# A change to a kernel

A Trainium2 kernel in raw Bass. Each change is traced through the code before it is run; then its result is given, and at the end why.

## The inputs

The reference program's inputs, by name, type and shape:

~~~text
x: float32 [100000, 128]
src: int32 [50000]
dst: int32 [50000]
edge_attr_20: float32 [50000, 20]
edge_weight: float32 [50000]
L0_gnn_W_conv0: float32 [128, 128]
L0_gnn_b_conv0: float32 [128]
L0_gnn_W_lin0: float32 [128, 128]
L0_gnn_b_lin0: float32 [128]
L0_gnn_W_conv1: float32 [128, 128]
L0_gnn_b_conv1: float32 [128]
L0_gnn_W_lin1: float32 [128, 128]
L0_gnn_b_lin1: float32 [128]
L1_gnn_W_in2f: float32 [128, 128]
L1_gnn_b_in2f: float32 [128]
L1_gnn_W_f1: float32 [128, 20]
L1_gnn_b_f1: float32 [128]
L1_gnn_W_f2: float32 [128, 128]
L1_gnn_b_f2: float32 [128]
L1_gnn_W_o1: float32 [128, 128]
L1_gnn_b_o1: float32 [128]
L1_gnn_W_o2: float32 [128, 128]
L1_gnn_b_o2: float32 [128]
L2_gnn_W: float32 [128, 128]
L2_gnn_b: float32 [128]
~~~

## The kernel

This version passes the check below. Parts that the changes do not touch are left out, as marked.

~~~python
from contextlib import ExitStack, contextmanager
import numpy as np
import concourse.bass as bass
from concourse import mybir
FP32, I32, BF16, F16 = mybir.dt.float32, mybir.dt.int32, mybir.dt.bfloat16, mybir.dt.float16
ALU, ACT, AX = mybir.AluOpType, mybir.ActivationFunctionType, mybir.AxisListType
P = 128
N, D = 100000, 128
E, R = 50000, 20
W = D + 4
AUX = D
J = 5
G = P * J
NG, NT = divmod(N, G)
EG, ET = divmod(E, G)
NTP, ETP = NT // J, ET // J
EPS = 1e-5
LOG2 = 0.6931471805599453
T = 4
STEPS = -(-N // (T * P))
B = 2
TILES, BLOCKS = STEPS * T, STEPS * B
# ... lines 23 to 28 left out
class Chain:
    def __init__(self, eng, sem, per_round=None):
        self.eng, self.sem, self.per_round, self.base, self.k = eng, sem, per_round, 0, 0
    def round(self, i):
        self.base, self.k = i * self.per_round, 0
    def __call__(self, ins):
        ins.then_inc(self.sem, 1)
        self.k += 1
        self.eng.wait_ge(self.sem, self.base + self.k)
    def end(self):
        assert self.k == self.per_round, (self.k, self.per_round)
def take(eng, sem, n):
    eng.wait_ge(sem, n)
    eng.nop().then_inc(sem, -n)
# ... lines 43 to 50 left out
class Kernel:
    def __init__(self, nc, ctx):
        self.nc, self.ctx, self.owned = nc, ctx, 0
    def sb(self, name, shape, dt=FP32):
        return self.ctx.enter_context(self.nc.sbuf_tensor(name, shape, dt))
    def ps(self, name, shape):
        return self.ctx.enter_context(self.nc.psum_tensor(name, shape, FP32))
    def sem(self, name):
        self.sems.append(self.pass_ctx.enter_context(self.nc.semaphore(name)))
        return self.sems[-1]
    def own(self, name, shape, dt=FP32):
        self.owned += 1
        return self.pass_ctx.enter_context(self.nc.sbuf_tensor(f"{name}_{self.owned}", shape, dt))
    def only(self, path):
        def part(program):
            def guarded(eng):
                if path is None:
                    return program(eng)
                at = ("sorted", "general").index(path)
# ... lines 70 to 73 left out
    def lasting_sem(self, name):
        return self.ctx.enter_context(self.nc.semaphore(name))
    @contextmanager
    def one_pass(self):
        self.sems = []
        with ExitStack() as self.pass_ctx:
            yield
            with self.nc.Block() as block:
                @block.gpsimd
                def _(pool):
                    for s in self.sems:
                        pool.sem_clear(s)
def load_constants(k, a):
# ... lines 87 to 89 left out
    rows = ["L0_gnn_b_conv0", "L0_gnn_b_lin0", "L0_gnn_b_conv1", "L0_gnn_b_lin1", "L1_gnn_b_in2f",
            "L1_gnn_b_f2", "L1_gnn_b_o1", "L1_gnn_b_o2", "L2_gnn_b"]
    k.ident, k.tri = k.sb("ident", [P, P]), k.sb("tri", [P, P])
    k.spare_i, k.spare = k.sb("spare_i", [P, 1], I32), k.sb("spare", [P, 1])
    k.eps, k.turn = k.sb("eps", [P, 1]), k.sb("turn", [P, 1])
    k.zeros = k.sb("zeros", [P, J, W])
    k.wt, k.bias = k.sb("wt", [P, len(mats), P]), k.sb("bias", [P, len(rows) + 2, D])
    k.f1, k.f1_t = k.sb("f1", [P, R]), k.sb("f1_t", [R, P])
    k.f1_bias = k.sb("f1_bias", [P, 1])
    k.o1_bias = k.sb("o1_bias", [P, 1])
    k.raw = k.own("raw", [P, len(mats), P])
    s_const, s_load, s_pe, s_sum = k.sem("s_const"), k.sem("s_load"), k.sem("s_pe"), k.sem("s_sum")
    psw = k.ps_a
    k.W = {m: k.wt[:, n, :] for n, m in enumerate(mats)}
    k.B = {m: k.bias[:, n, :] for n, m in enumerate(rows)}
    k.B["L0_0"], k.B["L0_1"] = k.bias[:, len(rows), :], k.bias[:, len(rows) + 1, :]
    n_mats = len(mats)
    with nc.Block() as block:
        @block.sync
        def _(sp):
            for n, m in enumerate(mats):
                sp.dma_start(k.raw[:, n, :], a[m]).then_inc(s_load, 16)
            for n, m in enumerate(rows):
                sp.dma_start(k.bias[:, n, :], a[m].rearrange("(o n) -> o n", o=1).to_broadcast([P, D])).then_inc(s_load, 16)
            sp.dma_start(k.f1[:, :], a["L1_gnn_W_f1"]).then_inc(s_load, 16)
            sp.dma_start(k.f1_bias[:, :], a["L1_gnn_b_f1"].rearrange("(n o) -> n o", o=1)).then_inc(s_load, 16)
            sp.dma_start(k.o1_bias[:, :], a["L1_gnn_b_o1"].rearrange("(n o) -> n o", o=1)).then_inc(s_load, 16)
        @block.gpsimd
        def _(pool):
            pool.memset(k.ident[:, :], 0.0).then_inc(s_const, 1)
            pool.memset(k.tri[:, :], 1.0).then_inc(s_const, 1)
            pool.memset(k.eps[:, :], EPS)
            pool.memset(k.zeros[:, :, :], 0.0)
            pool.iota(k.spare_i[:, :], [[0, 1]], base=N, channel_multiplier=1).then_inc(s_const, 1)
            pool.wait_ge(s_const, 3)
            pool.affine_select(out=k.ident[:, :], in_=k.ident[:, :], compare_op=ALU.not_equal, fill=1.0,
                               base=0, pattern=[[-1, P]], channel_multiplier=1).then_inc(s_const, 1)
            pool.affine_select(out=k.tri[:, :], in_=k.tri[:, :], compare_op=ALU.is_gt, fill=0.0,
                               base=0, pattern=[[-1, P]], channel_multiplier=1).then_inc(s_const, 1)
            pool.tensor_copy(k.spare[:, :], k.spare_i[:, :]).then_inc(s_const, 1)
        @block.tensor
        def _(pe):
            pe.wait_ge(s_const, 6)
            pe.wait_ge(s_load, 16 * (len(mats) + len(rows) + 3))
            for n in range(n_mats):
                if n:
                    pe.wait_ge(s_sum, n)
                nc.tensor.transpose(psw[:, 0, :], k.raw[:, n, :], k.ident[:, :]).then_inc(s_pe, 1)
            pe.wait_ge(s_sum, n_mats)
            nc.tensor.transpose(psw[0:R, 0, :], k.f1[:, :], k.ident[:, :]).then_inc(s_pe, 1)
        @block.vector
        def _(dve):
            for n in range(n_mats):
                dve.wait_ge(s_pe, n + 1)
                nc.vector.tensor_copy(k.wt[:, n, :], psw[:, 0, :]).then_inc(s_sum, 1)
            dve.wait_ge(s_pe, n_mats + 1)
            nc.vector.tensor_copy(k.f1_t[:, :], psw[0:R, 0, :]).then_inc(s_sum, 1)
            dve.wait_ge(s_load, 16 * (len(mats) + len(rows) + 3))
            for n in (0, 1):
                nc.vector.tensor_tensor(k.B[f"L0_{n}"], k.B[f"L0_gnn_b_conv{n}"], k.B[f"L0_gnn_b_lin{n}"],
                                        ALU.add).then_inc(s_sum, 1)
            dve.wait_ge(s_sum, n_mats + 3)
def clear_tables(k, tables, path):
    s_cleared = k.sem("s_cleared")
    n = 0
    with k.nc.Block() as block:
        @block.sync
        @k.only(path)
        def _(sp):
            with sp.Fori(0, NG) as i:
                for t in tables:
                    sp.dma_start(group_rows(t, i), k.zeros[:, :, :]).then_inc(s_cleared, 16)
            for t in tables:
                rest = N + P - NG * G
                sp.dma_start(t[NG * G:N + P, :].rearrange("(p j) w -> p j w", j=3), k.zeros[0:rest // 3, 0:3, :]).then_inc(s_cleared, 16)
            sp.wait_ge(s_cleared, 16 * len(tables) * (NG + 1))
def general_buffers(k):
    sb = k.own
    k.gidx, k.kidx, k.sidx = (sb(x, [P, J], I32) for x in ("gidx", "kidx", "sidx"))
    k.krow = sb("krow", [P, G], I32)
    k.rbf, k.rbf_t = sb("rbf", [P, J, R]), sb("rbf_t", [R, J, P])
    k.wcol, k.kcol, k.dup, k.tgt = (sb(x, [P, J]) for x in ("wcol", "kcol", "dup", "tgt"))
    k.mean, k.gap, k.var = (sb(x, [P, J]) for x in ("mean", "gap", "var"))
    k.std, k.rstd, k.lnv = (sb(x, [P, J]) for x in ("std", "rstd", "lnv"))
    k.stats = sb("stats", [P, J, 6])
    k.same, k.junk = sb("same", [P, J, P]), sb("junk", [P, P])
    k.rows, k.msg, k.summed = (sb(x, [P, J, W]) for x in ("rows", "msg", "summed"))
    k.h_t, k.z, k.az, k.fw, k.hf, k.res = (sb(x, [P, J, D]) for x in ("h_t", "z", "az", "fw", "hf", "res"))
def sorted_buffers(k):
    sb = k.own
    k.numbers = sb("numbers", [P, 2, B], I32)
    k.stage, k.plain = sb("stage", [P, 2, B, W]), sb("plain", [P, 2, B, D])
    k.ring = sb("ring", [P, RING * D])
# ... lines 183 to 190 left out
    k.idle, k.idle3 = sb("idle", [P, 1]), sb("idle3", [P, 1])
def edge_pass(k, a, name, path, mode, table, sums, gather_by, add_by):
# ... lines 193 to 196 left out
    s_idx, s_gidx, s_key, s_turn = (k.sem(f"{name}_{x}") for x in ("idx", "gidx", "key", "turn"))
    s_got, s_add = k.lasting_sem(f"{name}_got"), k.lasting_sem(f"{name}_add")
    s_chain, s_stat, s_std, s_norm = k.sem(f"{name}_chain"), k.sem(f"{name}_stat"), k.sem(f"{name}_std"), k.sem(f"{name}_norm")
    s_msg, s_sum, s_out, s_hid = k.sem(f"{name}_msg"), k.sem(f"{name}_sum"), k.sem(f"{name}_out"), k.sem(f"{name}_hid")
    s_act, s_tp, s_tpc, s_f1, s_ssp, s_fw = (k.sem(f"{name}_{x}") for x in ("act", "tp", "tpc", "f1", "ssp", "fw"))
    s_free = k.sem(f"{name}_free")
    s_preset, s_hid2 = k.sem(f"{name}_preset"), k.sem(f"{name}_hid2")
# ... lines 204 to 210 left out
    with nc.Block() as block:
        @block.sync
        @k.only(path)
        def _(sp):
            def body(i, tail):
                parts = ETP if tail else P
                sp.wait_ge(s_free, i + 1)
                if tail:
                    sp.wait_ge(s_preset, 1)
                col = lambda ap: ap[bass.ds(i * G, parts * J)].rearrange("(p j) -> p j", j=J)
                sp.dma_start(k.gidx[0:parts, :], col(gather_ap)).then_inc(s_gidx, 16)
                sp.dma_start(k.kidx[0:parts, :], col(key_ap)).then_inc(s_idx, 16)
                sp.dma_start(k.krow[:, 0:parts * J], key_ap[bass.ds(i * G, parts * J)].rearrange("(o n) -> o n", o=1)
                             .to_broadcast([P, parts * J])).then_inc(s_idx, 16)
                if weighted or filt:
                    sp.dma_start(k.wcol[0:parts, :], col(a["edge_weight"])).then_inc(s_idx, 16)
                if filt:
                    sp.dma_start(k.rbf[0:parts, :, :], group_rows(a["edge_attr_20"], i, parts)).then_inc(s_idx, 16)
            sp.nop().then_inc(s_free, 1)
            every_group(sp, body)
        @block.gpsimd
        @k.only(path)
        def _(pool):
            def body(i, tail):
                take(pool, s_gidx, 16)
                for j in range(J):
                    pool.indirect_dma_start(out=k.rows[:, j, 0:width], out_offset=None, in_=table,
                                            in_offset=bass.IndirectOffsetOnAxis(ap=k.gidx[:, j:j + 1], axis=0)).then_inc(s_got, 16)
                take(pool, s_key, 1)
                for j in range(J):
                    take(pool, s_out, 1)
                    pool.indirect_dma_start(out=sums, out_offset=bass.IndirectOffsetOnAxis(ap=k.sidx[:, j:j + 1], axis=0),
                                            in_=k.summed[:, j, :], in_offset=None, compute_op=ALU.add).then_inc(s_add, 16)
                    pool.wait_ge(s_add, 16 * (i * J + j + 1))
                    pool.tensor_tensor(k.turn[:, :], k.spare[:, :], k.spare[:, :], ALU.add).then_inc(s_turn, 1)
                    take(pool, s_turn, 1)
                pool.nop().then_inc(s_free, 1)
            every_group(pool, body)
        @block.vector
        @k.only(path)
        def _(dve):
# ... lines 252 to 308 left out
                    link(v.tensor_tensor(k.fw[:, :, :], k.ps_c[:, 0:J, :], k.B["L1_gnn_b_f2"].unsqueeze(1).to_broadcast([P, J, D]), ALU.add))
                    link(v.tensor_tensor(k.fw[:, :, :], k.fw[:, :, :], k.wcol[:, :].unsqueeze(2).to_broadcast([P, J, D]), ALU.mult))
                    link(v.tensor_tensor(k.hf[:, :, :], k.ps_b[:, 0:J, :], k.B["L1_gnn_b_in2f"].unsqueeze(1).to_broadcast([P, J, D]), ALU.add))
# ... lines 312 to 366 left out
def node_pass(k, a, name, path, kind, table, out, sums, residual=None):
# ... lines 368 to 370 left out
    s_chain, s_stat, s_std = k.sem(f"{name}_chain"), k.sem(f"{name}_stat"), k.sem(f"{name}_std")
    s_op, s_tp, s_tc, s_mm, s_done = (k.sem(f"{name}_{x}") for x in ("op", "tp", "tc", "mm", "done"))
    s_z, s_a, s_az = k.sem(f"{name}_z"), k.sem(f"{name}_a"), k.sem(f"{name}_az")
# ... lines 374 to 381 left out
    with nc.Block() as block:
        @block.sync
        @k.only(path)
        def _(sp):
            def body(i, parts):
                sp.wait_ge(s_done, i + 1)
                sp.dma_start(k.rows[0:parts, :, 0:width], group_rows(table, i, parts)).then_inc(s_in, 16)
                sp.dma_start(k.summed[0:parts, :, :], group_rows(sums, i, parts)).then_inc(s_in, 16)
                if residual is not None:
                    sp.dma_start(k.res[0:parts, :, :], group_rows(residual, i, parts)).then_inc(s_in, 16)
                sp.wait_ge(s_done, i + 2)
                sp.dma_start(group_rows(out, i, parts), k.msg[0:parts, :, 0:out_w]).then_inc(s_st, 16)
            sp.nop().then_inc(s_done, 1)
            sp.nop().then_inc(s_st, 16)
            every_group(sp, body)
            sp.wait_ge(s_st, 16 * (NG + 2))
        @block.vector
        @k.only(path)
        def _(dve):
            v = nc.vector
            link = Chain(dve, s_chain, {"first": 2 * J + 5 + 3 + 3, "mid": 4, "filter": 6, "linear": 3, "last": 2 * J + 6 + 4}[kind])
            def body(i, parts):
# ... lines 404 to 439 left out
                if kind != "last":
                    dve.wait_ge(s_mm, i + 1)
                    bias = {"first": k.B["L0_0"], "mid": k.B["L0_1"], "filter": k.B["L1_gnn_b_o2"], "linear": k.B["L2_gnn_b"]}[kind]
# ... lines 443 to 447 left out
                elif kind == "filter":
                    link(v.tensor_tensor(o, o, x, ALU.add))
                    v.memset(k.msg[:, :, D + 1:W], 0.0).then_inc(s_done, 1)
                elif kind == "linear":
                    link(v.tensor_copy(k.msg[:, :, D:W], k.rows[:, :, D:W]))
                    link(v.tensor_tensor(o, o, x, ALU.add))
                    v.tensor_copy(k.dup[:, :], k.rows[:, :, AUX]).then_inc(s_done, 1)
# ... lines 455 to 464 left out
        def _(act):
            s = nc.scalar
            def body(i, parts):
                if ln:
                    act.wait_ge(s_stat, i + 1)
                    s.activation(k.std[:, :], k.var[:, :], ACT.Sqrt, bias=k.eps[:, 0:1], scale=1.0 / D).then_inc(s_std, 1)
                if kind == "filter":
                    act.wait_ge(s_a, i + 1)
                    s.activation(k.fw[:, :, :], k.z[:, :, :], ACT.Abs).then_inc(s_std, 1)
                    act.wait_ge(s_std, 4 * i + 1)
                    s.activation(k.fw[:, :, :], k.fw[:, :, :], ACT.Exp, scale=-1.0).then_inc(s_std, 1)
                    act.wait_ge(s_std, 4 * i + 2)
                    s.activation(k.fw[:, :, :], k.fw[:, :, :], ACT.Ln, bias=1.0).then_inc(s_std, 1)
                    act.wait_ge(s_stat, i + 1)
                    s.activation(k.lnv[:, :], k.mean[:, :], ACT.Ln).then_inc(s_std, 1)
                    act.wait_ge(s_std, 4 * i + 4)
                    s.activation(k.std[:, :], k.lnv[:, :], ACT.Exp, scale=0.5).then_inc(s_az, 1)
            if ln or kind == "filter":
                every_group(act, body)
        @block.tensor
        @k.only(path)
        def _(pe):
            t = nc.tensor
            def body(i, parts):
                src = k.fw if kind in ("first", "mid") else k.summed
# ... lines 490 to 500 left out
                for j in range(J):
# ... lines 502 to 507 left out
                    else:
                        last = t.matmul(k.ps_c[:, j, :], k.az[:, j, :], k.W["L2_gnn_W"], start=True, stop=True)
                if kind == "filter":
                    last.then_inc(s_z, 1)
                    pe.wait_ge(s_op, i + 1)
                    for j in range(J):
                        last = t.matmul(k.ps_c[:, j, :], k.z[:, j, :], k.W["L1_gnn_W_o2"], start=True, stop=True)
# ... lines 515 to 520 stand in the diff
    s_hot, s_hist, s_link, s_tot, s_first, s_place = (k.sem(f"plan_{x}") for x in ("hot", "hist", "link", "tot", "first", "place"))
    C = -(-BLOCKS // P)
    psa, psb = k.ps_a[:, :, :].rearrange("p a b -> p (a b)"), k.ps_b[:, :, :].rearrange("p a b -> p (a b)")
    halves = [(0, 512), (512, TILES)]
    names = ["dst", "src", "edge_weight"]
    if True:
        sb = k.own
# ... lines 528 to 533 stand in the diff
        hi_i, lo_i = sb("hi_i", [P, C * P], I32), sb("lo_i", [P, C * P], I32)
        hi, lo = sb("hi", [P, C * P]), sb("lo", [P, C * P])
        tile_i, tile_no = sb("tile_i", [P, TILES], I32), sb("tile_no", [P, TILES])
        tile_h, lane_h = sb("tile_h", [P, TILES], F16), sb("lane_h", [P, P], F16)
        hot_hi, hot_lo = sb("hot_hi", [P, 2, TILES], BF16), sb("hot_lo", [P, 2, P], BF16)
        start, b0i, b0, lasti, last = sb("start", [P, TILES + 1]), sb("b0i", [P, TILES], I32), sb("b0", [P, TILES]), sb("lasti", [P, TILES], I32), sb("last", [P, TILES])
        base_i, base, bad = sb("base_i", [P, TILES], I32), sb("base", [P, TILES]), sb("bad", [P, TILES])
        ones, total, junk = sb("ones", [P, P]), sb("total", [P, 4]), sb("plan_junk", [P, TILES])
        part_i, part = sb("part_i", [P, C], I32), sb("part", [P, C])
        at_block = sb("at_block", [P, C, B, TILES])
        slot_i = sb("slot_i", [P, TILES], I32)
# ... lines 545 to 553 stand in the diff
                    sp.dma_start(tile[FULL - full * P:FULL - full * P + 1, full, 0:rest],
                                 ap[FULL * P:FULL * P + rest].rearrange("(o n) -> o n", o=1)).then_inc(s_load, 16)
            @block.gpsimd
            def _(pool):
                pool.memset(raw[:, :, :], -1).then_inc(s_set, 1)
# ... lines 559 to 564 stand in the diff
                pool.iota(part_i[:, :], [[P, C]], base=0, channel_multiplier=1).then_inc(s_rows, 1)
            @block.vector
            def _(dve):
                v = nc.vector
                link = Chain(dve, s_link, None)
                dve.wait_ge(s_rows, 3)
                link(v.tensor_copy(tile_no[:, :], tile_i[:, :]))
                link(v.tensor_copy(tile_h[:, :], tile_no[:, :]))
                link(v.tensor_copy(k.lane[:, :], k.lane_i[:, :]))
                link(v.tensor_copy(lane_h[:, :], k.lane[:, :]))
# ... lines 575 to 591 stand in the diff
                link(v.tensor_copy(lo[:, :], lo_i[:, :]))
                def hot(b, s):
                    v.tensor_scalar(hot_hi[:, s, :], tile_h[:, :], hi[:, bass.ds(b, 1)], None, ALU.is_equal)
                    v.tensor_scalar(hot_lo[:, s, :], lane_h[:, :], lo[:, bass.ds(b, 1)], None, ALU.is_equal).then_inc(s_hot, 1)
                hot(0, 0)
                hot(1, 1)
                with dve.Fori(1, BLOCKS // 2) as u:
# ... lines 599 to 601 left out
                dve.wait_ge(s_hist, BLOCKS)
# ... lines 603 to 605 left out
                dve.wait_ge(s_first, 1)
# ... lines 607 to 634 left out
                v.memset(junk[:, 0:1], 0.0).then_inc(s_tot, 1)
# ... lines 636 to 638 left out
                dve.wait_ge(s_place, 3)
                link(v.tensor_reduce(total[:, 0:1], k.ps_c[:, 0, 0:4], op=ALU.add, axis=AX.X))
                link(v.tensor_scalar(total[:, 0:1], total[:, 0:1], 0.0, None, ALU.is_gt))
                link(v.tensor_copy(k.paths[:, 1:2], total[0:1, 0:1]))
                link(v.tensor_scalar(total[:, 0:1], total[:, 0:1], -1.0, 1.0, ALU.mult, ALU.add))
                link(v.tensor_copy(k.paths[:, 0:1], total[0:1, 0:1]))
            @block.tensor
# ... lines 646 to 652 stand in the diff
                    turned.then_inc(s_tp, 1)
                def count(b, s, start=False, stop=False):
                    pe.wait_ge(s_hot, b + 1)
                    for m, n in halves:
                        counted = t.matmul(psb[:, m:n], hot_lo[:, s, :], hot_hi[:, s, m:n], start=start, stop=stop)
                    counted.then_inc(s_hist, 1)
                count(0, 0, True)
# ... lines 660 to 666 left out
                for m, n in halves:
                    summed = t.matmul(psa[:, m:n], ones[:, :], k.degree[:, m:n], start=True, stop=True)
                summed.then_inc(s_first, 1)
# ... lines 670 to 675 left out
                t.matmul(k.ps_c[:, 0, 0:4], ones[:, :], total[:, :], start=True, stop=True).then_inc(s_place, 1)
def sorted_pass(k, a, name, kind, table, out):
# ... lines 678 to 683 left out
    s_x = [k.sem(f"{name}_x{s}") for s in range(4)]
    s_res = [k.sem(f"{name}_res{s}") for s in range(4)]
    s_got = [k.lasting_sem(f"{name}_got{s}") for s in range(2)]
    s_stored = [k.sem(f"{name}_stored{s}") for s in range(2)]
    (s_stage, s_numbers, s_elink, s_evar, s_estd, s_escale, s_relu, s_eturned, s_plain_t, s_eproduct, s_edges,
     s_nlink, s_nvar, s_nstd, s_nscale, s_h, s_select, s_turned, s_h_t, s_product, s_pre, s_out) = (
        k.sem(f"{name}_{x}") for x in (
# ... lines 691 to 695 left out
    bias = {"first": k.B["L0_0"], "mid": k.B["L0_1"], "linear": k.B["L2_gnn_b"], "last": None}[kind]
    rest = N - (STEPS - 1) * T * P
    def bank(ps, s):
        return ps[:, T * (s % 2):T * (s % 2) + T, :]
    def in_ring(e, q, n):
        return bass.ds(e % (RING // B) * ring_w + q * D, n * D)
    def uses(i, s, slots, n):
        return (i - s % slots) * (16 * n // slots) + 16 * n
    def x_of(i, s):
        return uses(i, s, 4, 1) + (16 if isinstance(i, int) and i == STEPS - 1 else 0)
    def known(i, least):
        return not isinstance(i, int) or i >= least
    def live(e):
        return not isinstance(e, int) or 0 <= e < STEPS
# ... lines 710 to 734 left out
    with nc.Block() as block:
        @block.sync
        @k.only("sorted")
        def _(sp):
            def load(i, s):
                for tile, ap, w, sem in ((k.x, table, in_w, s_x), (k.res4, a["x"], D, s_res)):
                    if tile is k.res4 and kind != "mid":
                        continue
                    if isinstance(i, int) and i == STEPS - 1:
                        lo = i * T * P
# ... lines 745 to 748 left out
            def store(i, s):
                sp.wait_ge(s_out, i + 1)
                y = k.y[:, s % 2, :, 0:out_w]
                if isinstance(i, int) and i == STEPS - 1:
                    lo = i * T * P
# ... lines 754 to 773 left out
        def _(pool):
            pool.nop().then_inc(s_stage, 2)
            def edges(e, s):
                s = s % 2
                take(pool, s_stage, 1)
                pool.tensor_copy(k.numbers[:, s, :], k.src_col[:, bass.ds(e * B, B)]).then_inc(s_numbers, 1)
                take(pool, s_numbers, 1)
                for q in range(B):
                    pool.indirect_dma_start(out=k.stage[:, s, q, 0:in_w], out_offset=None, in_=table,
                                            in_offset=bass.IndirectOffsetOnAxis(ap=k.numbers[:, s, q:q + 1], axis=0)).then_inc(s_got[s], 16)
            with pool.Fori(0, STEPS // 2) as u:
                for s in range(2):
                    edges(2 * u + s, s)
# ... lines 787 to 863 left out
        def _(act):
            sc = nc.scalar
            def edges(e, s):
                if live(e) and norm_edges:
# ... lines 868 to 873 left out
                    for q in range(B):
                        message = k.plain[:, o, q, :] if edge_product else k.ring[:, in_ring(e, q, 1)]
                        made = sc.activation(message, k.stage[:, o, q, 0:D], ACT.Relu, bias=k.eshift[:, o, q:q + 1], scale=k.erstd[:, o, q:q + 1])
# ... lines 877 to 886 left out
                if edge_product and live(e - 3):
                    o, last = (s - 3) % 2, e - 3
                    act.wait_ge(s_eproduct, last + 1)
                    if weighted:
                        for q in range(B):
                            made = sc.activation(k.ring[:, in_ring(last, q, 1)], k.ps_sum[:, o, q * D:(q + 1) * D], ACT.Copy,
                                                 scale=k.weight_col[:, bass.ds(last * B + q, 1)])
                    else:
                        made = sc.activation(k.ring[:, in_ring(last, 0, B)], k.ps_sum[:, o, 0:B * D], ACT.Copy)
                    made.then_inc(s_edges, 1)
            def front(i, s):
                o = s % 2
                if norm_nodes:
# ... lines 900 to 902 left out
                    for j in range(T):
                        made = sc.activation(k.h[:, o, j, :], k.x[:, s, j, 0:D], ACT.Relu, bias=k.nshift[:, o, j:j + 1], scale=k.nrstd[:, o, j:j + 1])
                    made.then_inc(s_h, 1)
                elif kind == "mid":
                    act.wait_ge(s_x[s], x_of(i, s))
                    for j in range(T):
                        made = sc.activation(k.h[:, o, j, :], k.x[:, s, j, 0:D], ACT.Copy, scale=k.count[:, bass.ds(i * T + j, 1)])
                    made.then_inc(s_h, 1)
            def back(i, s, more):
                if two_products:
                    act.wait_ge(s_turned, i + 1)
                    sc.activation(k.h_t2[:, s % 2, :, :], bank(k.ps_a, s), ACT.Copy).then_inc(s_h_t, 1)
                if kind == "first" and known(i, 2):
                    rectify(i - 2, s)
            def rectify(i, s):
                y = k.y[:, s % 2, :, 0:D]
                act.wait_ge(s_pre, i + 1)
                sc.activation(y, y, ACT.Relu).then_inc(s_out, 1)
# ... lines 921 to 926 left out
        def _(pe):
            t = nc.tensor
            def edges(e, s):
                if edge_product and live(e):
# ... lines 931 to 933 left out
                    else:
                        pe.wait_ge(s_got[o], uses(e, s, 2, B))
# ... lines 936 to 950 left out
            def back(i, s, more):
                o = s % 2
                if two_products:
                    pe.wait_ge(s_h, i + 1)
                    for j in range(T):
                        last = t.transpose(bank(k.ps_a, s)[:, j, :], k.h[:, o, j, :], k.ident[:, :])
                    last.then_inc(s_turned, 1)
# ... lines 958 to 961 left out
            def sums(i, s, more):
                where, o = bank(k.ps_c, s), s % 2
                _, places = nc.values_load_multi_w_load_instructions(
                    k.slots[0:1, bass.ds(i * T * B, T * B)], engines=[mybir.EngineType.PE], min_val=0,
                    max_val=(RING - 1) * D, skip_runtime_bounds_check_because="a remainder by the ring's size, times a row")
                if known(i, 2):
                    pe.wait_ge(s_pre if kind == "first" else s_out, i - 1)
                if kind == "last":
                    pe.wait_ge(s_h, i + 1)
# ... lines 971 to 980 left out
                                        start=(kind == "linear" and q == 0),
                                        stop=(q == B - 1 and (kind != "last" or j == T - 1)), skip_group_check=kind == "last")
                last.then_inc(s_product, 1)
            every_step(pe, edges, front, back)
            if two_products:
                sums(STEPS - 1, 3, False)
def build(nc, **a):
    with ExitStack() as ctx:
        k = Kernel(nc, ctx)
        tables = [nc.dram_tensor(f"table{n}", [N, w], FP32, kind="Internal").ap() for n, w in enumerate((D, D, W, W))]
        sums = [nc.dram_tensor(f"sums{n}", [N + P, W], FP32, kind="Internal").ap() for n in range(5)]
        k.ps_a, k.ps_b, k.ps_c = (k.ps(f"ps_{c}", [P, 8, P]) for c in "abc")
# ... lines 993 to 998 stand in the diff
        k.paths = k.sb("paths", [1, 2], I32)
        with k.one_pass():
            load_constants(k, a)
        with k.one_pass():
            plan_pass(k, a)
        with k.one_pass():
            clear_tables(k, sums[2:3], None)
# ... lines 1006 to 1009 left out
        with k.one_pass():
            sorted_pass(k, a, "t1", "mid", tables[0], tables[1])
        with k.one_pass():
            edge_pass(k, a, "e0", "general", "h", x, sums[0], "src", "dst")
        with k.one_pass():
            node_pass(k, a, "n0", "general", "first", x, tables[0], sums[0])
        with k.one_pass():
            edge_pass(k, a, "e1", "general", "plain", tables[0], sums[1], "src", "dst")
# ... lines 1018 to 1024 stand in the diff
            sorted_pass(k, a, "t3", "linear", tables[2], tables[3])
        with k.one_pass():
            sorted_pass(k, a, "t4", "last", tables[3], a["out"])
        with k.one_pass():
            edge_pass(k, a, "e3", "general", "weight", tables[2], sums[3], "src", "dst")
        with k.one_pass():
# ... lines 1031 to 1052 left out
~~~

## The check

Each version is built for the chip and then run in the instruction-level simulator with its race detector on. The run must end, and the outputs must be finite and agree with the reference within bounds. A version can fail by a data race, a semaphore race, a deadlock, NaN or inf, wrong values, a read of memory that it has not written, or a refusal by the build. The simulator fills memory that was never written with NaN and refuses most reads of bytes that still belong to an earlier tile.

## Change 1, to the kernel above

~~~diff
--- before.py
+++ after.py
@@ -515,6 +515,243 @@
                 last.then_inc(s_mm, 1)
             if kind != "last":
                 every_group(pe, body)
+def filter_edges(k, a, name, table, sums):
+    nc = k.nc
+    PAIR, pairs = 2 * P, -(-E // (2 * P))
+    sb = k.own
+    sidx = sb("sidx", [P, 2, 2], I32)
+    numbers = sb("numbers", [P, 2, 2], I32)
+    krow = sb("krow", [P, 2, PAIR], I32)
+    rbf = sb("rbf", [P, 2, 2, R])
+    rbf_t, h_t = sb("rbf_t", [R, 2, PAIR]), sb("h_t", [P, 2, PAIR])
+    rows = sb("rows", [P, 2, 2, D])
+    h, hf, z, soft, ssp, fw = (sb(x, [P, 2, 2, D]) for x in ("h", "hf", "z", "soft", "ssp", "fw"))
+    same = sb("same", [P, 2, 2, PAIR])
+    msg, summed = sb("msg", [P, 2, 2, W]), sb("summed", [P, 2, 2, W])
+    stats, mv = sb("stats", [P, 2, 2, 6]), sb("mv", [P, 2, 2, 2])
+    lnv, rstd, shift = (sb(x, [P, 2, 2]) for x in ("lnv", "rstd", "shift"))
+    dup, tgt = sb("dup", [P, 2]), sb("tgt", [P, 2])
+    junk, idle = sb("junk", [P, PAIR]), sb("idle", [P, 2])
+    earlier = sb("earlier", [P, 2, PAIR])
+    s_got = [k.lasting_sem(f"{name}_got{s}") for s in range(2)]
+    s_add = k.lasting_sem(f"{name}_add")
+    s_krow, s_rbf = [k.sem(f"{name}_krow{s}") for s in range(2)], [k.sem(f"{name}_rbf{s}") for s in range(2)]
+    (s_free, s_numbers, s_chain, s_var, s_rstd, s_scale, s_h, s_turned, s_turned_sb, s_first, s_z, s_hf, s_lnz, s_act,
+     s_ssp, s_second, s_fw, s_keys, s_msg, s_sums, s_summed, s_link, s_preset, s_filled, s_added, s_soft, s_copied) = (
+        k.sem(f"{name}_{x}") for x in (
+            "free", "numbers", "chain", "var", "rstd", "scale", "h", "turned", "turned_sb", "first", "z", "hf", "lnz", "act",
+            "ssp", "second", "fw", "keys", "msg", "sums", "summed", "link", "preset", "filled", "added", "soft", "copied"))
+    def pair(tile, s):
+        return tile[:, s % 2, :, :]
+    def bank(ps, s, at, n=PAIR):
+        return ps[:, :, :].rearrange("p a b -> p (a b)")[:, 512 * (s % 2) + at:512 * (s % 2) + at + n]
+    def uses(i, s, n):
+        return (i - s % 2) * (8 * n) + 16 * n
+    def known(i, least):
+        return not isinstance(i, int) or i >= least
+    def live(i):
+        return not isinstance(i, int) or 0 <= i < pairs
+    def every_round(eng, stages):
+        def one(i, s):
+            for n, stage in stages:
+                if live(i - n):
+                    stage(i - n, (s - n) % 2)
+        for i in range(6):
+            one(i, i % 2)
+        with eng.Fori(3, pairs // 2 - 1) as u:
+            for s in range(2):
+                one(2 * u + s, s)
+        for i in range(pairs - 2, pairs + 5):
+            one(i, i % 2)
+    with nc.Block() as block:
+        @block.sync
+        def _(sp):
+            def radial(i, s):
+                if known(i, 2):
+                    sp.wait_ge(s_turned, i - 1)
+                if isinstance(i, int) and i == pairs - 1:
+                    lo = i * PAIR
+                    sp.dma_start(rbf[0:E - lo, s, 0, :], a["edge_attr_20"][lo:E, :]).then_inc(s_rbf[s], 16)
+                else:
+                    sp.dma_start(pair(rbf, s), a["edge_attr_20"][bass.ds(i * PAIR, PAIR), :].rearrange("(q p) r -> p q r", p=P)).then_inc(s_rbf[s], 16)
+            def keys(i, s):
+                if known(i, 2):
+                    sp.wait_ge(s_keys, i - 1)
+                if isinstance(i, int) and i == pairs - 1:
+                    sp.wait_ge(s_preset, 1)
+                    lo = i * PAIR
+                    sp.dma_start(krow[:, s, 0:E - lo], a["src"][lo:E].rearrange("(o n) -> o n", o=1).to_broadcast([P, E - lo])).then_inc(s_krow[s], 16)
+                else:
+                    sp.dma_start(krow[:, s, :], a["src"][bass.ds(i * PAIR, PAIR)].rearrange("(o n) -> o n", o=1).to_broadcast([P, PAIR])).then_inc(s_krow[s], 16)
+            every_round(sp, ((0, radial), (2, keys)))
+        @block.gpsimd
+        def _(pool):
+            pool.nop().then_inc(s_free, 2)
+            def gather(i, s):
+                take(pool, s_free, 1)
+                pool.tensor_copy(numbers[:, s, :], k.dst_col[:, bass.ds(i * 2, 2)]).then_inc(s_numbers, 1)
+                take(pool, s_numbers, 1)
+                for q in range(2):
+                    pool.indirect_dma_start(out=rows[:, s, q, :], out_offset=None, in_=table,
+                                            in_offset=bass.IndirectOffsetOnAxis(ap=numbers[:, s, q:q + 1], axis=0)).then_inc(s_got[s], 16)
+            def scatter(i, s):
+                take(pool, s_summed, 1)
+                for q in range(2):
+                    pool.indirect_dma_start(out=sums, out_offset=bass.IndirectOffsetOnAxis(ap=sidx[:, s, q:q + 1], axis=0),
+                                            in_=summed[:, s, q, :], in_offset=None, compute_op=ALU.add).then_inc(s_add, 16)
+            def added(i, s):
+                pool.wait_ge(s_add, 32 * (i + 1))
+                pool.tensor_tensor(idle[:, 0:1], k.spare[:, :], k.spare[:, :], ALU.add).then_inc(s_added, 1)
+                take(pool, s_added, 1)
+            every_round(pool, ((5, scatter), (0, gather), (5, added)))
+        @block.vector
+        def _(dve):
+            v = nc.vector
+            link = Chain(dve, s_chain, 2)
+            klink = Chain(dve, s_link, 8)
+            def normalise(i, s):
+                link.round(i)
+                dve.wait_ge(s_got[s], uses(i, s, 2))
+                v.tensor_tensor(idle[:, 1:2], k.spare[:, :], k.spare[:, :], ALU.add)
+                for q in range(2):
+                    v.bn_stats(stats[:, s, q, :], rows[:, s, q, :]).then_inc(s_chain, 1)
+                link.k += 2
+                dve.wait_ge(s_chain, link.base + link.k)
+                v.tensor_tensor(idle[:, 1:2], k.spare[:, :], k.spare[:, :], ALU.add)
+                v.bn_aggr(mv[:, s, 0, :], stats[:, s, 0, :])
+                v.bn_aggr(mv[:, s, 1, :], stats[:, s, 1, :]).then_inc(s_var, 1)
+                dve.wait_ge(s_rstd, i + 1)
+                v.scalar_tensor_tensor(shift[:, s, :], mv[:, s, :, 0], -1.0, rstd[:, s, :], ALU.mult, ALU.mult).then_inc(s_scale, 1)
+                link.end()
+            def hidden(i, s):
+                dve.wait_ge(s_first, i + 1)
+                v.tensor_scalar(pair(z, s), bank(k.ps_b, s, 0).rearrange("p (q n) -> p q n", q=2), k.f1_bias[:, 0:1], 0.0, ALU.add, ALU.max).then_inc(s_z, 1)
+                v.tensor_tensor(pair(hf, s), bank(k.ps_b, s, PAIR).rearrange("p (q n) -> p q n", q=2),
+                                k.B["L1_gnn_b_in2f"].unsqueeze(1).to_broadcast([P, 2, D]), ALU.add).then_inc(s_hf, 1)
+            def hidden_end(i, s):
+                dve.wait_ge(s_act, i + 1)
+                dve.wait_ge(s_z, i + 1)
+                v.scalar_tensor_tensor(pair(ssp, s), pair(z, s), -LOG2, pair(soft, s), ALU.add, ALU.add).then_inc(s_ssp, 1)
+            def keys(i, s):
+                if isinstance(i, int) and i == pairs - 1:
+                    v.memset(krow[:, s, :], -1).then_inc(s_preset, 1)
+                klink.round(i)
+                dve.wait_ge(s_krow[s], uses(i, s, 1))
+                if known(i, 2):
+                    dve.wait_ge(s_sums, i - 1)
+                for q in range(2):
+                    v.tensor_scalar(same[:, s, q, :], krow[:, s, :], k.add_col[:, bass.ds(i * 2 + q, 1)], None, ALU.is_equal).then_inc(s_link, 1)
+                klink.k += 2
+                dve.wait_ge(s_link, klink.base + klink.k)
+                for q in range(2):
+                    klink(v.tensor_tensor_reduce(out=junk[:, :], in0=same[:, s, q, :], in1=earlier[:, q, :], scale=1.0, scalar=0.0,
+                                                 op0=ALU.mult, op1=ALU.add, accum_out=dup[:, q:q + 1]))
+                key = k.add_col[:, bass.ds(i * 2, 2)]
+                klink(v.tensor_scalar(dup[:, :], dup[:, :], 1.0, None, ALU.min))
+                klink(v.tensor_scalar(tgt[:, :], key, -1.0, k.spare[:, 0:1], ALU.mult, ALU.add))
+                klink(v.tensor_tensor(tgt[:, :], tgt[:, :], dup[:, :], ALU.mult))
+                klink(v.tensor_tensor(tgt[:, :], tgt[:, :], key, ALU.add))
+                if known(i, 2):
+                    dve.wait_ge(s_add, 32 * (i - 1))
+                v.tensor_copy(sidx[:, s, :], tgt[:, :]).then_inc(s_keys, 1)
+                klink.end()
+            def messages(i, s):
+                dve.wait_ge(s_second, i + 1)
+                v.tensor_tensor(pair(fw, s), bank(k.ps_c, s, 0).rearrange("p (q n) -> p q n", q=2),
+                                k.B["L1_gnn_b_f2"].unsqueeze(1).to_broadcast([P, 2, D]), ALU.add).then_inc(s_fw, 1)
+                dve.wait_ge(s_fw, i + 1)
+                for q in range(2):
+                    made = v.scalar_tensor_tensor(msg[:, s, q, 0:D], fw[:, s, q, :], k.weight_col[:, bass.ds(i * 2 + q, 1)], hf[:, s, q, :], ALU.mult, ALU.mult)
+                made.then_inc(s_msg, 1)
+            v.memset(msg[:, :, :, D:W], 1.0)
+            v.memset(earlier[:, 0, P:PAIR], 0.0)
+            v.memset(earlier[:, 1, 0:P], 1.0)
+            v.tensor_copy(earlier[:, 0, 0:P], k.tri[:, :]).then_inc(s_filled, 1)
+            v.tensor_copy(earlier[:, 1, P:PAIR], k.tri[:, :]).then_inc(s_filled, 1)
+            dve.wait_ge(s_filled, 2)
+            every_round(dve, ((3, keys), (3, messages), (2, hidden), (0, normalise), (2, hidden_end)))
+        @block.scalar
+        def _(act):
+            sc = nc.scalar
+            def normalise(i, s):
+                act.wait_ge(s_var, i + 1)
+                sc.activation(lnv[:, s, :], mv[:, s, :, 1], ACT.Ln, bias=k.eps[:, 0:1]).then_inc(s_lnz, 1)
+                act.wait_ge(s_lnz, i + 1)
+                sc.activation(rstd[:, s, :], lnv[:, s, :], ACT.Exp, scale=-0.5).then_inc(s_rstd, 1)
+                act.wait_ge(s_scale, i + 1)
+                act.wait_ge(s_rstd, i + 1)
+                if known(i, 2):
+                    act.wait_ge(s_turned, i - 1)
+                for q in range(2):
+                    made = sc.activation(h[:, s, q, :], rows[:, s, q, :], ACT.Relu, bias=shift[:, s, q:q + 1], scale=rstd[:, s, q:q + 1])
+                made.then_inc(s_h, 1)
+            def turned(i, s):
+                act.wait_ge(s_turned, i + 1)
+                act.nop().then_inc(s_free, 1)
+                if known(i, 2):
+                    act.wait_ge(s_first, i - 1)
+                sc.activation(rbf_t[:, s, :], bank(k.ps_a, s, PAIR)[0:R, :], ACT.Copy)
+                sc.activation(h_t[:, s, :], bank(k.ps_a, s, 0), ACT.Copy).then_inc(s_turned_sb, 1)
+            def soften(i, s):
+                act.wait_ge(s_first, i + 1)
+                act.wait_ge(s_z, i + 1)
+                act.wait_ge(s_hf, i + 1)
+                if known(i, 2):
+                    act.wait_ge(s_ssp, i - 1)
+                what = soft[:, s, :, :].rearrange("p q n -> p (q n)")
+                sc.activation(what, bank(k.ps_b, s, 0), ACT.Abs, bias=k.f1_bias[:, 0:1]).then_inc(s_soft, 1)
+                act.wait_ge(s_soft, 3 * i + 1)
+                sc.activation(what, what, ACT.Exp, scale=-1.0).then_inc(s_soft, 1)
+                act.wait_ge(s_soft, 3 * i + 2)
+                sc.activation(what, what, ACT.Ln, bias=1.0).then_inc(s_act, 1)
+                act.nop().then_inc(s_soft, 1)
+            def copy_sums(i, s):
+                act.wait_ge(s_sums, i + 1)
+                act.wait_ge(s_keys, i + 1)
+                if known(i, 2):
+                    act.wait_ge(s_add, 32 * (i - 1))
+                sc.activation(summed[:, s, :, :], k.ps_sum[:, s, 0:2 * W].rearrange("p (q w) -> p q w", q=2), ACT.Copy).then_inc(s_copied, 1)
+                act.wait_ge(s_copied, i + 1)
+                act.nop().then_inc(s_summed, 1)
+            every_round(act, ((4, copy_sums), (2, soften), (1, turned), (0, normalise)))
+        @block.tensor
+        def _(pe):
+            t = nc.tensor
+            def turn(i, s):
+                pe.wait_ge(s_h, i + 1)
+                pe.wait_ge(s_rbf[s], uses(i, s, 1))
+                if known(i, 2):
+                    pe.wait_ge(s_turned_sb, i - 1)
+                for q in range(2):
+                    t.transpose(bank(k.ps_a, s, q * P, P), h[:, s, q, :], k.ident[:, :])
+                    last = t.transpose(bank(k.ps_a, s, PAIR + q * P, P)[0:R, :], rbf[:, s, q, :], k.ident[:, :])
+                last.then_inc(s_turned, 1)
+            def first(i, s):
+                pe.wait_ge(s_turned_sb, i + 1)
+                if known(i, 2):
+                    pe.wait_ge(s_act, i - 1)
+                    pe.wait_ge(s_hf, i - 1)
+                t.matmul(bank(k.ps_b, s, 0), k.f1_t[:, :], rbf_t[:, s, :], start=True, stop=True)
+                for q in range(2):
+                    last = t.matmul(bank(k.ps_b, s, PAIR + q * P, P), h_t[:, s, q * P:(q + 1) * P], k.W["L1_gnn_W_in2f"], start=True, stop=True)
+                last.then_inc(s_first, 1)
+            def second(i, s):
+                pe.wait_ge(s_ssp, i + 1)
+                if known(i, 2):
+                    pe.wait_ge(s_fw, i - 1)
+                for q in range(2):
+                    last = t.matmul(bank(k.ps_c, s, q * P, P), ssp[:, s, q, :], k.W["L1_gnn_W_f2"], start=True, stop=True)
+                last.then_inc(s_second, 1)
+            def sum_equal(i, s):
+                pe.wait_ge(s_msg, i + 1)
+                pe.wait_ge(s_keys, i + 1)
+                if known(i, 2):
+                    pe.wait_ge(s_copied, i - 1)
+                for q in range(2):
+                    for c in range(2):
+                        last = t.matmul(k.ps_sum[:, s, q * W:(q + 1) * W], same[:, s, c, q * P:(q + 1) * P], msg[:, s, c, :], start=(c == 0), stop=(c == 1))
+                last.then_inc(s_sums, 1)
+            every_round(pe, ((3, sum_equal), (1, first), (0, turn), (2, second)))
 def plan_pass(k, a):
     nc = k.nc
     s_load, s_set, s_rows, s_tp, s_col = (k.sem(f"plan_{x}") for x in ("load", "set", "rows", "tp", "col"))
@@ -528,6 +765,7 @@
         raw = sb("key_rows", [P, C, P], I32)
         nxt = sb("next_rows", [P, C, P], I32)
         srow = sb("src_rows", [P, C, P], I32)
+        arow, arow_f = sb("add_rows", [P, C, P], I32), sb("arow_f", [P, C, P])
         wrow = sb("weight_rows", [P, C, P])
         rows_f, srow_f, late = sb("rows_f", [P, C, P]), sb("srow_f", [P, C, P]), sb("late", [P, C, P])
         key_col = sb("key_col", [P, C * P], I32)
@@ -545,9 +783,9 @@
         with nc.Block() as block:
             @block.sync
             def _(sp):
-                sp.wait_ge(s_set, 4)
+                sp.wait_ge(s_set, 5)
                 full = FULL // P
-                for tile, ap in ((raw, a["dst"]), (srow, a["src"]), (wrow, a["edge_weight"]), (nxt, a["dst"][1:E])):
+                for tile, ap in ((raw, a["dst"]), (srow, a["src"]), (wrow, a["edge_weight"]), (arow, a["src"]), (nxt, a["dst"][1:E])):
                     rest = ap.shape[0] - FULL * P
                     sp.dma_start(tile[:, 0:full, :], ap[0:full * P * P].rearrange("(c b e) -> b c e", b=P, e=P)).then_inc(s_load, 16)
                     sp.dma_start(tile[0:FULL - full * P, full, :], ap[full * P * P:FULL * P].rearrange("(b e) -> b e", e=P)).then_inc(s_load, 16)
@@ -559,6 +797,7 @@
                 pool.memset(srow[:, :, :], 0).then_inc(s_set, 1)
                 pool.memset(wrow[:, :, :], 0.0).then_inc(s_set, 1)
                 pool.memset(nxt[:, :, :], N).then_inc(s_set, 1)
+                pool.iota(arow[:, :, :], [[0, C], [1, P]], base=N, channel_multiplier=0).then_inc(s_set, 1)
                 pool.memset(ones[:, :], 1.0)
                 pool.iota(tile_i[:, :], [[1, TILES]], base=0, channel_multiplier=0).then_inc(s_rows, 1)
                 pool.iota(k.lane_i[:, :], [[1, P]], base=0, channel_multiplier=0).then_inc(s_rows, 1)
@@ -575,17 +814,19 @@
                 link(v.tensor_copy(part[:, :], part_i[:, :]))
                 link(v.tensor_scalar(base_i[:, :], tile_i[:, :], 2, 1, ALU.logical_shift_right, ALU.logical_shift_left))
                 link(v.tensor_copy(base[:, :], base_i[:, :]))
-                dve.wait_ge(s_load, 16 * 12)
+                dve.wait_ge(s_load, 16 * 15)
                 link(v.tensor_copy(rows_f[:, :, :], raw[:, :, :]))
                 link(v.tensor_copy(srow_f[:, :, :], srow[:, :, :]))
+                link(v.tensor_copy(arow_f[:, :, :], arow[:, :, :]))
                 link(v.tensor_copy(late[:, :, :], nxt[:, :, :]))
                 v.tensor_tensor(late[:, :, :], late[:, :, :], rows_f[:, :, :], ALU.is_lt).then_inc(s_col, 1)
                 dve.wait_ge(s_col, 1)
                 link(v.tensor_reduce(total[:, 0:1], late[:, :, :].rearrange("p c e -> p (c e)"), op=ALU.add, axis=AX.X))
-                for n, tile in enumerate((key_col, k.src_col, k.weight_col)):
+                for n, tile in enumerate((key_col, k.src_col, k.weight_col, k.add_col)):
                     dve.wait_ge(s_tp, n + 1)
                     v.tensor_copy(tile[:, :], psa[:, 0:C * P]).then_inc(s_col, 1)
                     dve.wait_ge(s_col, n + 2)
+                link(v.tensor_scalar(k.dst_col[:, :], key_col[:, :], 0, None, ALU.max))
                 link(v.tensor_scalar(hi_i[:, :], key_col[:, :], 7, None, ALU.arith_shift_right))
                 link(v.tensor_scalar(lo_i[:, :], key_col[:, :], P - 1, None, ALU.bitwise_and))
                 link(v.tensor_copy(hi[:, :], hi_i[:, :]))
@@ -646,7 +887,7 @@
             def _(pe):
                 t = nc.tensor
                 pe.wait_ge(s_set, 4)
-                for n, tile in enumerate((rows_f, srow_f, wrow)):
+                for n, tile in enumerate((rows_f, srow_f, wrow, arow_f)):
                     pe.wait_ge(s_col, n + 1)
                     for c in range(C):
                         turned = t.transpose(psa[:, c * P:(c + 1) * P], tile[:, c, :], k.ident[:, :])
@@ -993,6 +1234,7 @@
         k.ps_sum = k.ps("ps_sum", [P, 2, 512])
         x = a["x"]
         k.src_col, k.weight_col = k.sb("src_col", [P, 4 * P], I32), k.sb("weight_col", [P, 4 * P])
+        k.dst_col, k.add_col = k.sb("dst_col", [P, 4 * P], I32), k.sb("add_col", [P, 4 * P])
         k.lane_i, k.lane = k.sb("lane_i", [P, P], I32), k.sb("lane", [P, P])
         k.degree, k.count, k.inverse = (k.sb(x, [P, TILES]) for x in ("degree", "count", "inverse"))
         k.slots, k.place = k.sb("slots", [1, TILES * B], I32), k.sb("place", [P, TILES * B])
@@ -1018,7 +1260,7 @@
         with k.one_pass():
             node_pass(k, a, "n1", "general", "mid", tables[0], tables[1], sums[1], x)
         with k.one_pass():
-            edge_pass(k, a, "e2", None, "filter", tables[1], sums[2], "dst", "src")
+            filter_edges(k, a, "e2", tables[1], sums[2])
         with k.one_pass():
             node_pass(k, a, "n2", None, "filter", tables[1], tables[2], sums[2])
         with k.one_pass():
~~~

### Trace

1. Hunks in order:
   - `filter_edges` is new: 256 edges per pair, two slots, own SBUF tiles, `ps_a/ps_b/ps_c/ps_sum`, 27 listed semaphores plus `s_got`, `s_add`, `s_krow`, `s_rbf`.
   - `plan_pass` gains `arow`/`arow_f`. `s_set` goes to 5 for SP, `s_load` to 240, and an iota and one conversion are added.
   - A fourth transpose fills `k.add_col`, and `k.dst_col` comes from `key_col`.
   - `build` adds two `[P, 512]` int32 tensors and calls `filter_edges` for e2.

2. Constants. `N=100000` gives STEPS=196, TILES=784, BLOCKS=392, C=4, C*P=512. `pairs` is ceil(50000/256)=196, so columns 0..391 are used. Pair 195 begins at 49920 and has 80 real edges: block 390 has lanes 0..79, block 391 has none.

3. Plan counts. Five tiles at three DMAs each is 15, matching `16 * 15`. Five Pool increments (four memsets, one iota) match `s_set, 5`. The iota `[[0, C], [1, P]]` with `base=N` gives N+e in every block row, and the src load overwrites the real edges. The partial row `[6:7, 3, 0:80]` is right.

4. Does PE transpose `arow_f` before it exists? `link(v.tensor_copy(arow_f...` precedes the `late` compare that raises `s_col` to 1. PE's n=3 waits `s_col` 4, raised by the third copy, so psa is also free. DVE's n=3 waits `s_tp` 4. Values up to 100127 are exact in fp32. Later waits on `s_link` or `s_col` in the omitted lines cannot be judged.

5. `dst_col` is max(key, 0), so padding gathers row 0, a legal index. `add_col` padding holds N+lane, inside the N+P rows of `sums`.

6. Loop: static rounds 0..5, Fori u=3..96 for rounds 6..193, then 194..200. Stage 5 reaches pair 195 at round 200. The smallest dynamic index is 6-5=1, in `scatter`, which has no `known`. Stages that use `known` get at least 2 there.

7. Chains. `normalise` adds 2 to match 2. `keys` adds 2, then 2 reductions, then 4 operations, matching 8. `uses(2,0,2)`=64 matches two gathers per use, and `uses(2,0,1)`=32 matches one load.

8. Rows and index reuse. Gather i takes token i+1 of 2 + completed `turned`, so `turned(i-2)` is past. That waits `s_turned`, hence `s_h`, hence both reads of `rows` and the gather that read `numbers`. Closed.

9. `ps_b` bank s is read by DVE and ACT. Can they collide? The Trainium skill's PSUM page makes even two reads of one bank a collision. `soften` waits `s_z` and `s_hf` at i+1, so both DVE reads have ended. PE's `first(i+2)` waits `s_act` and `s_hf`. Closed.

10. `ps_a`: `turn(i)` waits `s_turned_sb` i-1, on the second of two ACT copies in a FIFO. `ps_c`: `second` waits `s_fw` i-1. `ps_sum`: `sum_equal` waits `s_copied` i-1. The two groups in a `ps_sum` bank run one after the other, so the second `start` clears nothing still accumulating.

11. `ssp` reuse: `hidden_end(i)` follows `messages(i-1)` in the same DVE round, which waits `second(i-1)`. `msg` and `same` follow `dve.wait_ge(s_sums, i - 1)`. `shift(i)` follows `s_got`, and that gather followed `turned(i-2)`. `z` and `soft` close through `s_ssp` and `s_act`; `hf` closes through `s_msg`, which PE's `sum_equal(i)` waits for before `first(i+2)`, and `s_first`.

12. ACT in-place chain: Abs makes 3i+1, Exp 3i+2, the nop 3i+3. The next round waits 3i+4, so an early nop cannot substitute for Abs. Closed.

13. Deadlock? In round r, DVE `messages(r-3)` needs PE `second(r-3)` of round r-1. `hidden(r-2)` needs `first(r-2)`, also r-1. `normalise(r)` needs ACT `normalise(r)`, after `soften(r-2)`, which needs only the earlier `hidden(r-2)`. PE `turn(r)` precedes `second(r-2)`, whose `ssp` follows DVE `normalise(r)`; that does not need `turn(r)`. `keys(r-3)` needs `scatter(r-5)`, first in Pool's round r. No cycle.

14. Last pair: DVE memsets `krow` slot 1 to -1 and raises `s_preset` before waiting for the load; SP waits it. Partial `rbf` keeps finite rows of pair 193. No unwritten read.

15. Values. `same` compares 256 keys with each lane's key; `earlier` covers block 0 entirely for block 1, and `tri` within a block. A later duplicate becomes `spare`, N+p. The softplus form relu + ln(1+exp(-|x|)) - LOG2 agrees algebraically. The int32 pointer scalar `k.add_col[...]` is readable at its own dtype under the skill's VectorE page.

16. Scatter. Two accumulating DMAs are issued with nothing between:
   `for q in range(2): pool.indirect_dma_start(out=sums, ... compute_op=ALU.add).then_inc(s_add, 16)`.
   Only `added` waits, for `32 * (i + 1)`, after both. Pair i+1 follows that wait, so pairs are ordered, and sharing the semaphore is harmless because only the full count is awaited.

17. Can the two DMAs name one row? Real target rows are unique across the pair by step 15. Spare rows are not: `spare[p]` is N+p for both q. In pair 195, padding matches nothing in `krow` (real keys or -1), so `dup` is 0 and `tgt` stays N+lane. DMA q=0 names N+80..N+127 from lanes 80..127; DMA q=1 names N+0..N+127. Rows N+80..N+127 are in both, whatever the input data. Two duplicates on one lane of the two blocks would do likewise earlier.

18. Does anything order them? They sit on one Pool queue. The skill's DMA page says DMAs are not ordered by engine or queue, and that an accumulate beside another access of the same bytes needs a wait on the earlier semaphore. The old body had `pool.wait_ge(s_add, 16 * (i * J + j + 1))` after every scatter; the new one has none between q=0 and q=1. So two read-modify-writes of the same DRAM bytes are unordered. Padding adds zeros there and spare rows are not real node rows, so the sums of real nodes stay right; the fault is the overlap itself.

19. Space: the new pass owns roughly 35 KiB of tiles, and the lasting growth is 4 KiB; the full total cannot be formed.

20. Weighing: the handshakes, counts and values close. The one open place is the pair of accumulates on spare rows, certain in pair 195. A detector that compares rows, or whole tables, would report it; one that exempts accumulates of one queue would not, and that leaves considerable doubt. The forecast is a data race in DRAM.

Verdict before the run: it fails with a data race (chance of passing: 49 in 100).

### Result

The version failed with a data race.

~~~text
RaceCondition: Single-core race (core 0)
READ(sums2) without proper synchronization with prior op WRITE(sums2) that updates e2_add to 6256, but this READ only waited on e2_add >= 6240 since its last clear or decrement (6 increments before that are not counted). Both are SDMA packets (numbered per (queue, engine) ring, over the whole run, in the order their producers registered them): prior is packet #1566 on SWDGE queue 0 (qPoolDynamic) engine 8; current is packet #1567 on SWDGE queue 0 (qPoolDynamic) engine 8: same ring (engine 8), but no packet from #1566 up to (not including) #1567 carries DMB, and a bit on the later packet itself [cut]
Prior Instruction I-8910 :  PL DMACopy out=[dt.float32@sums2_set:[[132, 100128], [1, 132]]] in=[dt.float32@summed_210_set+264:[[528, 128], [1, 132]], dt.int32@sidx_195_set+2:[[4, 128], [1, 1]], R[Pool_last_index_8908]] queue=qPoolDynamic mode=Copy oob_is_err=True cce_op=AluOpType.add single_packet=False ant_dge_precooked=False  update:S[e2_add]+=16
Current Instruction I-8913 :  PL DMACopy out=[dt.float32@sums2_set:[[132, 100128], [1, 132]]] in=[dt.float32@summed_210_set+396:[[528, 128], [1, 132]], dt.int32@sidx_195_set+3:[[4, 128], [1, 1]], R[Pool_last_index_8911]] queue=qPoolDynamic mode=Copy oob_is_err=True cce_op=AluOpType.add single_packet=False ant_dge_precooked=False  update:S[e2_add]+=16
~~~

## Trying a fix

Steps 16 to 18 found it. e2_add 6256 is 32 * 195 + 16, the q=0 scatter of pair 195 (I-8910); I-8913, q=1, had waited only for 6240. A wait for 32 * i + 16 before q=1 is needed. The message is cut; edge_pass already waits per scatter.

~~~diff
--- before.py
+++ after.py
@@ -598,4 +598,8 @@
                 take(pool, s_summed, 1)
                 for q in range(2):
+                    if q:
+                        pool.wait_ge(s_add, 32 * i + 16)
+                        pool.tensor_tensor(idle[:, 0:1], k.spare[:, :], k.spare[:, :], ALU.add).then_inc(s_added, 1)
+                        take(pool, s_added, 1)
                     pool.indirect_dma_start(out=sums, out_offset=bass.IndirectOffsetOnAxis(ap=sidx[:, s, q:q + 1], axis=0),
                                             in_=summed[:, s, q, :], in_offset=None, compute_op=ALU.add).then_inc(s_add, 16)
~~~

The q=1 accumulate now starts after all 16 increments of q=0, and `added` still orders it before the next pair. The wait needs only an earlier Pool DMA, so it adds no cycle. `s_added` is raised and taken on Pool alone and returns to 0; no space is added. The race appeared in the last pair, so most rounds had already run. What remains is a hidden fault in a later pass or in the values, which seems less likely than a pass. Chance of passing: 85 in 100.

The patched version passed the check.

The run confirms that a wait between the two scatters of a pair removes the race, and that no other fault then shows. The patch cures it; the patched version was not run on a chip. It gives up the overlap of a pair's two accumulates. The added `tensor_tensor` and `take` follow the pattern of `added`; no run shows whether the wait alone suffices. `edge_pass` needs no mending.

## Why change 1 failed

The deciding rule is on the Trainium skill's DMA page: an accumulate beside another access of the same bytes must wait for the earlier DMA's semaphore. Within one ring a read after an earlier write is not ordered. Before the change, `edge_pass` waited on `s_add` after every scatter, so spare rows could repeat from one scatter to the next.

On a chip the overlap is real and additions could be lost (not run). They fall on spare rows, and node groups end at row 100000, so outputs should survive.

The trace in hindsight. The forecast was right, and steps 16 to 18 decided it.

Step 19 is false: "roughly 35 KiB of tiles". Added up, the tiles of `filter_edges` take 32424 bytes per partition, about 31.7 KiB. Step 13 is wrong that `soften(r-2)` "needs only the earlier `hidden(r-2)`": it also waits on `s_ssp`, which `hidden_end(r-4)` raised two rounds before, so there is still no cycle.

The result settles step 20's doubt: the checker does not exempt two accumulates on one queue, even on the same ring. Step 17's earlier collisions, duplicates on one lane of both blocks, are not what it reported; the wait in the patched version stands in every pair and so covers them too. Step 4 left the omitted waits on `s_link` and `s_col` open; the patched version passed with them unchanged.

To carry over. When a wait after each accumulating scatter becomes one wait per group, list every target row of the group's DMAs, spare and padding rows of the last partial group included, and check that no row occurs in two of them; where one can, keep a wait for the earlier DMA's full count before the later one.
